# A change to a kernel

A Trainium2 kernel in raw Bass. Each change is traced through the code before it is run; then its result is given, and at the end why.

## The inputs

From the reference program:

~~~python
kernel_name = 'mk_prb_d1_jaxref_r4_b98e42'
~~~

The reference program's inputs, by name, type and shape:

~~~text
L0_attn_x: float32 [1, 4096, 256]
L0_attn_in_proj_w: float32 [1024, 256]
L0_attn_conv_w: float32 [512, 1, 4]
L0_attn_conv_b: float32 [512]
L0_attn_x_proj_w: float32 [48, 512]
L0_attn_dt_proj_w: float32 [512, 16]
L0_attn_dt_proj_b: float32 [512]
L0_attn_A_log: float32 [512, 16]
L0_attn_D_param: float32 [512]
L0_attn_out_proj_w: float32 [256, 512]
L0_ffn_wqkv: float32 [2, 256, 1536]
L0_ffn_q_scale: float32 [2, 64]
L0_ffn_k_scale: float32 [2, 64]
L0_ffn_wo: float32 [2, 512, 256]
L0_ffn_ln_g: float32 [2, 256]
L0_ffn_ln_b: float32 [2, 256]
L0_ffn_w1: float32 [2, 256, 1364]
L0_ffn_b1: float32 [2, 1364]
L0_ffn_w2: float32 [2, 682, 256]
L0_ffn_b2: float32 [2, 256]
~~~

## The kernel

This version passes the check below. Parts that the changes do not touch are left out, as marked.

~~~python
import numpy as np
import concourse.bass as bass
from concourse import mybir
from contextlib import ExitStack
P = 128
TOKENS, D = 4096, 256
T = 512
CHUNKS = TOKENS // T
WIN = 128
NW = T // WIN
FT = D // P
INNER = 512
NJ = INNER // P
STATES = 16
TAPS = 4
# ... lines 16 to 21 left out
NH = -(-HID // P)
LAST = HID - (NH - 1) * P
LAYERS = 2
EPS = 1e-5
UNITS = STATES * NJ
GROUP = 2
# ... lines 28 to 34 stand in the diff
C_CB = C_CW + NJ * TAPS
C_DTB = C_CB + NJ
C_DP = C_DTB + NJ
C_LG = C_DP + NJ
C_LB = C_LG + LAYERS * FT
C_B1A = C_LB + LAYERS * FT
C_B1G = C_B1A + LAYERS * NH
NPAR = C_B1G + LAYERS * NH
PE_ORDER = """
# ... lines 44 to 60 stand in the diff
s(0,1) pT(0,0) s(0,2) turn(q,1) conv(0) turn(k,1) pT(0,1) s(0,3) conv(1) o(0,0) conv(2) pT(0,2) s(1,0)
o(0,1) conv(3) start(0) start(1) pT(0,3) s(1,1) o(0,2) pT(1,0) o(0,3) turn(q,2) s(1,2) pT(1,1) dt(0)
dt(1) dt(2) dt(3) turn(k,2) o(1,0) s(1,3) pT(1,2) o(1,1) dtmax u scan wo(0) scan s(2,0) scan pT(1,3)
s(2,1) o(1,2) scan scan turn(q,3) pT(2,0) o(1,3) s(2,2) scan scan pT(2,1) o(2,0) s(2,3) pT(2,2)
turn(k,3) wo(1) scan o(2,1) stats(0) scan hn(0) s(3,0) scan scan scan pT(2,3) o(2,2) h(0,0) h(0,1) scan
scan h(0,2) h(0,3) scan h(0,4) h(0,5) s(3,1) scan scan pT(3,0) w2(0) scan scan o(2,3) scan turn(q,4)
s(3,2) pT(3,1) scan turn(k,4) o(3,0) scan s(3,3) pT(3,2) o(3,1) scan wo(2) scan s(4,0) pT(3,3) scan
s(4,1) o(3,2) scan scan turn(q,5) pT(4,0) s(4,2) o(3,3) pT(4,1) scan scan s(4,3) o(4,0) scan pT(4,2)
turn(k,5) wo(3) scan o(4,1) stats(1) scan hn(1) scan s(5,0) pT(4,3) scan scan h(1,0) scan h(1,1) scan
h(1,2) o(4,2) h(1,3) scan h(1,4) scan h(1,5) scan scan s(5,1) w2(1) pT(5,0) o(4,3) scan scan scan s(5,2)
turn(q,6) scan turn(k,6) scan pT(5,1) o(5,0) s(5,3) scan pT(5,2) o(5,1) wo(4) scan s(6,0) scan pT(5,3)
o(5,2) s(6,1) scan scan pT(6,0) o(5,3) turn(q,7) s(6,2) scan scan turn(k,7) pT(6,1) wo(5) o(6,0) s(6,3)
pT(6,2) o(6,1) stats(2) scan hn(2) scan s(7,0) pT(6,3) scan scan h(2,0) h(2,1) h(2,2) o(6,2) scan scan
h(2,3) h(2,4) h(2,5) scan s(7,1) pT(7,0) w2(2) scan s(7,2) o(6,3) scan pT(7,1) scan s(7,3) o(7,0)
pT(7,2) scan wo(6) scan scan scan o(7,1) pT(7,3) o(7,2) +norm(0) +xn(0) skip gate o(7,3) +turn(q,0)
+turn(k,0) branch(0) wo(7) stats(3) hn(3) branch(1) h(3,0) +s(0,0) h(3,1) h(3,2) h(3,3) +norm(1) h(3,4)
h(3,5) w2(3) +xn(1)
"""
ACT_ORDER = """
s(0,1) xnT(1) q(1) pT(0,0) s(0,2) in(0) k(1) in(1) pT(0,1) in(2) s(0,3) in(3) heads(1) pT(0,2) s(1,0)
pT(0,3) silu s(1,1) xdbl q(2) pT(1,0) v(1) dt(0) dt(1) s(1,2) pT(1,1) dt(2) dt(3) k(2) oT(0) softplus
s(1,3) pT(1,2) dA dA dA heads(2) dA dA s(2,0) pT(1,3) q(3) s(2,1) pT(2,0) v(2) dA dA s(2,2) oT(1)
pT(2,1) dA k(3) s(2,3) pT(2,2) dA dA heads(3) s(3,0) hT(0) dA pT(2,3) dA dA h(0,0) h(0,1) dA h(0,2)
h(0,3) dA h(0,4) h(0,5) dA s(3,1) dA dA dA x2T(0) pT(3,0) q(4) v(3) dA dA k(4) dA dA s(3,2) pT(3,1)
oT(2) dA s(3,3) pT(3,2) heads(4) dA s(4,0) pT(3,3) dA s(4,1) q(5) pT(4,0) dA dA dA dA v(4) s(4,2) oT(3)
pT(4,1) k(5) dA dA s(4,3) pT(4,2) heads(5) hT(1) dA dA dA dA s(5,0) h(1,0) h(1,1) h(1,2) dA dA h(1,3)
h(1,4) h(1,5) dA dA pT(4,3) dA s(5,1) pT(5,0) dA dA x2T(1) q(6) oT(4) v(5) dA s(5,2) k(6) dA dA dA dA
pT(5,1) s(5,3) pT(5,2) dA heads(6) dA s(6,0) pT(5,3) s(6,1) pT(6,0) q(7) v(6) dA dA oT(5) dA s(6,2) k(7)
pT(6,1) s(6,3) pT(6,2) heads(7) dA dA dA hT(2) s(7,0) pT(6,3) dA h(2,0) h(2,1) h(2,2) dA h(2,3) h(2,4)
h(2,5) dA dA s(7,1) dA dA dA pT(7,0) v(7) s(7,2) pT(7,1) dA oT(6) s(7,3) z(0) z(1) pT(7,2) z(2) pT(7,3)
+xnT(0) z(3) +q(0) +k(0) oT(7) +v(0) hT(3) +heads(0) h(3,0) h(3,1) h(3,2) +s(0,0) h(3,3) h(3,4) h(3,5)
"""
POOL_ORDER = """
halo q(1) turn(q,1) turn(k,1) q(2) silu scan turn(q,2) turn(k,2) scan scan q(3) turn(q,3) scan scan scan
scan turn(k,3) stats(0) scan q(4) scan scan scan scan scan scan scan scan scan scan scan scan turn(q,4)
turn(k,4) scan scan scan scan q(5) scan scan scan scan scan turn(q,5) turn(k,5) scan scan stats(1) scan
scan scan scan scan scan scan q(6) scan scan scan scan scan turn(q,6) scan turn(k,6) scan scan scan scan
scan scan scan q(7) turn(q,7) turn(k,7) stats(2) scan scan outer(0) scan scan scan scan scan scan scan
scan scan scan +norm(0) carry +q(0) scan scan +turn(q,0) +turn(k,0) stats(3) outer(1) +norm(1) scan scan
"""
SP_ORDER = """
# ... lines 102 to 108 stand in the diff
    out = []
    for word in order.split():
        name, _, args = word.lstrip("+").rstrip(")").partition("(")
        out.append((int(word[0] == "+"), name, *(int(a) if a.isdigit() else a for a in args.split(",") if a)))
    return out
def build(nc, io):
# ... lines 115 to 117 left out
    ctx = ExitStack()
    def sb(name, shape, dt=f32):
        return ctx.enter_context(nc.sbuf_tensor(name, shape, dt))
    inw = sb("inw", [P, FT, 2 * INNER])
    xpw = sb("xpw", [P, NJ, XROWS])
    dtw = sb("dtw", [XROWS, INNER])
    outw = sb("outw", [P, NJ, D])
    wo = sb("wo", [P, LAYERS, NJ, D])
    w1 = sb("w1", [P, LAYERS, FT, 2 * HID])
    w2 = sb("w2", [P, LAYERS, NH, D])
    par = sb("par", [P, NPAR])
    qks = sb("qks", [P, LAYERS, 4, DH])
    ident = sb("ident", [P, P])
# ... lines 131 to 136 left out
    xtok = sb("xtok", [P, NW, D])
    tab = sb("tab", [P, 2, 4, DH])
    bc = sb("bc", [P, 2, GROUP, 2, T])
    xnT = sb("xnT", [P, FT, 1 + T])
    xin = sb("xin", [P, NJ, TAPS - 1 + T])
    halo = sb("halo", [P, NJ, TAPS - 1])
    xconv = sb("xconv", [P, NJ, T])
    dt_sb = sb("dt_sb", [P, NJ, T])
    xdbl = sb("xdbl", [XROWS, T])
    dA = sb("dA", [P, DA_RING, T])
    hb = sb("hb", [P, H_RING, T])
    state = sb("state", [P, UNITS])
    X = sb("X", [P, NW, D])
    stats = sb("stats", [P, NW, 2, 6])
    mv = sb("mv", [P, NW, 2])
    rstd = sb("rstd", [P, NW])
    x2T = sb("x2T", [P, FT, 1 + T])
# ... lines 154 to 165 left out
    pT = sb("pT", [P, 2, 4, WIN])
    o_sb = sb("o_sb", [P, HEADS * DH])
    oT = sb("oT", [P, NJ, WIN])
    sh = sb("sh", [P, LAYERS, NW, P])
    stats2 = sb("stats2", [P, 2, 2, 6])
    mv2 = sb("mv2", [P, 2, 2])
    rstd2 = sb("rstd2", [P, 2])
    hn = sb("hn", [P, 2, D])
# ... lines 174 to 189 stand in the diff
    mask0_ready = Signal("mask0_ready", 1)
    tab_loaded = [Signal(f"tab_loaded{s}", D16 * LAYERS * NW // 2) for s in range(2)]
    wqkv_loaded = [Signal(f"w{c}_loaded", D16 * LAYERS) for c in "qkv"]
    bc_stored = Signal("bc_stored", D16)
    bc_loaded = [Signal(f"bc_loaded{s}", D16 * NGROUPS // 2) for s in range(2)]
    shifted = [Signal(f"shifted{w}", D16 * LAYERS) for w in range(NW)]
    carried = [Signal(f"carried{w}", D16 * LAYERS) for w in range(NW)]
    out_stored = [Signal(f"out_stored{h}", D16) for h in range(2)]
    stats_ready = Signal("stats_ready", NW)
    mv_ready = Signal("mv_ready", NW)
    eps_added = Signal("eps_added", 2)
    rstd_ready = Signal("rstd_ready", 2)
    xn_ready = Signal("xn_ready", NW)
    x0_ready = Signal("x0_ready", NW)
    full = [ctx.enter_context(nc.semaphore(f"bank_full{b}")) for b in range(BANKS)]
# ... lines 205 to 209 left out
    conv_step = Signal("conv_step", NJ * (TAPS - 1))
# ... lines 211 to 213 left out
    dtmin_ready = Signal("dtmin_ready", NJ)
    dtexp_ready = Signal("dtexp_ready", NJ)
    dtlog_ready = Signal("dtlog_ready", NJ)
    dt_ready = Signal("dt_ready", NJ)
    u_ready = Signal("u_ready", NJ)
    dA_ready = Signal("dA_ready", UNITS)
    dBx_ready = Signal("dBx_ready", SUMS)
# ... lines 221 to 228 stand in the diff
    branch_added = Signal("branch_added", 2)
    outer_added = Signal("outer_added", 2)
    xnT_carried = Signal("xnT_carried", 1)
    x2T_carried = Signal("x2T_carried", 1)
    NA = LAYERS * NW
# ... lines 234 to 263 left out
    consts_loaded = ctx.enter_context(nc.semaphore("consts_loaded"))
    weights_loaded = ctx.enter_context(nc.semaphore("weights_loaded"))
    memory_set = ctx.enter_context(nc.semaphore("memory_set"))
    casts_done = ctx.enter_context(nc.semaphore("casts_done"))
    a_exp = ctx.enter_context(nc.semaphore("a_exp"))
    a_ready = ctx.enter_context(nc.semaphore("a_ready"))
# ... lines 270 to 273 left out
    for later, stage, *n in stages_of(PE_ORDER):
        if stage == "xnT":
            group(("xnT", n[0]), (xnT_ready, n[0] + 1))
# ... lines 277 to 286 left out
        elif stage == "heads":
# ... lines 288 to 295 left out
        elif stage == "oT":
            group(("oT", n[0]), (oT_ready, n[0] + 1))
        elif stage == "wo":
            group(("wo", n[0]), (x1_ready, n[0] + 1))
        elif stage == "hT":
            group(("hT", n[0]), (hT_ready, FT * (n[0] + 1)))
        elif stage == "h":
            group(("h", *n), (hid_ready, n[0] * NH + n[1] + 1))
        elif stage == "w2":
            group(("w2", n[0]), (x2_ready, n[0] + 1))
        elif stage == "x2T":
            group(("x2T", n[0]), (x2T_ready, n[0] + 1))
# ... lines 308 to 313 left out
    at = {group_: n for n, group_ in enumerate(passes)}
    def bank(it, name):
        return ring[at[it, name] % BANKS]
    def freed(it, name):
        n = at[it, name] - BANKS
        if n < 0:
            return memory_set, N_SET
        before, reader = passes[n]
        sig, count = emptied[reader]
        return sig.at(before, count)
    def done(it, name):
        return full[at[it, name] % BANKS], 1
    def filled(it, name):
        if (it, name) not in at:
# ... lines 328 to 333 stand in the diff
    def heads_of(p):
        first = 4 * (p // 2) + p % 2
        return first, first + 2
    def run_pass(order, of_chunk, c):
# ... lines 338 to 340 left out
    block = ctx.enter_context(nc.Block())
    def prime(eng, signals):
        for s in signals:
            eng.sem_inc(s.sem, s.per_chunk)
# ... lines 345 to 351 stand in the diff
        sp.dma_start(hb[:, 0, :], io["mask"]).then_inc(consts_loaded, D16)
        sp.dma_start(hb[:, 1, 0:2 * WIN], io["mask0"]).then_inc(consts_loaded, D16)
        def stages(it):
            def load_x(h):
                sp.wait_ge(*outer_added.at(it, h - 1))
                sp.sem_inc(passed, 1)
                rows = io["x"][bass.ds(it * T + h * 2 * WIN, 2 * WIN), :]
# ... lines 359 to 363 left out
            def load_wqkv(l, i):
                sp.wait_ge(*filled(it, ("qkv"[i], NW - 1 if l else NA - 1)))
                sp.sem_inc(passed, 1)
                sp.dma_start(wqkv[:, :, i * 512:(i + 1) * 512], io["wqkv"][:, l, :, i * 512:(i + 1) * 512])\
                  .then_inc(wqkv_loaded[i].sem, D16)
            def load_tab(a):
                sp.wait_ge(*tabs_ready.at(it, a - 1))
                sp.sem_inc(passed, 1)
                sp.dma_start(tab[:, a % 2, :, :],
                             io["tab"][bass.ds(it * T + (a % NW) * WIN, WIN), :, :])\
                  .then_inc(tab_loaded[a % 2].sem, D16)
            def load_bc(g):
                sp.wait_ge(*hC_ready.at(it, (g - 1) * NJ))
                sp.sem_inc(passed, 1)
                rows = 2 * GROUP
# ... lines 379 to 381 left out
            def shift(l, w):
                a = l * NW + w
                sp.wait_ge(*x1_ready.at(it, a + 1))
                sp.sem_inc(passed, 1)
                sp.wait_ge(*hn_ready.at(it, hn_reads(l, w)))
                sp.sem_inc(passed, 1)
                sp.dma_start(sh[1:P, l, w, :], X[0:P - 1, w, P:D]).then_inc(shifted[w].sem, D16)
                sp.wait_ge(*hn_ready.at(it, hn_carry(l, w)))
                sp.sem_inc(passed, 1)
                sp.dma_start(sh[0:1, l, (w + 1) % NW, :], X[P - 1:P, w, P:D]).then_inc(carried[w].sem, D16)
            def hn_reads(l, w):
                return 4 * (l * 2 + w // 2) + 4 - hn_ready.per_chunk
            def hn_carry(l, w):
                if w == NW - 1:
                    return 4 * (l * 2) + 4
                return hn_reads(l, w + 1)
            def store_bc():
                sp.wait_ge(*xdbl_ready.at(it, 1))
                sp.sem_inc(passed, 1)
                sp.wait_ge(*bc_loaded[0].at(it, 0))
                sp.sem_inc(passed, 1)
                sp.wait_ge(*bc_loaded[1].at(it, 0))
                sp.sem_inc(passed, 1)
                sp.dma_start(scratch, xdbl[0:2 * STATES, :]).then_inc(bc_stored.sem, D16)
                sp.wait_ge(*bc_stored.at(it, D16))
                sp.sem_inc(passed, 1)
# ... lines 408 to 410 left out
            def scan_step():
                scans[0] += 1
                g, rest = divmod(scans[0] - 2, GROUP * NJ)
                if rest == 0 and 0 < g < NGROUPS - 1:
                    load_bc(g + 1)
            def projected(i, a):
                if i == 1 and 1 <= a < NA - 1:
# ... lines 418 to 423 stand in the diff
                    sp.sem_inc(passed, 1)
                else:
                    sp.wait_ge(*x2_ready.at(it, NF))
                    sp.sem_inc(passed, 1)
                rows = io["out"][bass.ds(it * T + h * 2 * WIN, 2 * WIN), :]
                sp.dma_start(rows.rearrange("(w p) d -> p w d", p=P), X[:, 2 * h:2 * h + 2, :])\
# ... lines 430 to 436 stand in the diff
            sp.dma_start(wqkv[:, :, i * 512:(i + 1) * 512], io["wqkv"][:, 0, :, i * 512:(i + 1) * 512])\
              .then_inc(wqkv_loaded[i].sem, D16)
        for dst, src in [(inw, io["inw"]), (xpw, io["xpw"]), (wo, io["wo"]), (w1, io["w1"]), (w2, io["w2"]),
                         (outw, io["outw"])]:
            sp.dma_start(dst[tuple(slice(None) for _ in dst.shape)], src).then_inc(weights_loaded, D16)
        sp.dma_start(dtw[2 * STATES:XROWS, :], io["dtw"]).then_inc(weights_loaded, D16)
        sp.wait_ge(memory_set, N_SET)
        for c in range(0, CHUNKS):
            run_pass(SP_ORDER, of_chunk, c)
        sp.wait_ge(*out_stored[0].at(CHUNKS - 1, D16))
        sp.wait_ge(*out_stored[1].at(CHUNKS - 1, D16))
# ... lines 448 to 454 stand in the diff
                    x2_ready])
        dve.wait_ge(consts_loaded, N_CONST * D16)
        dve.wait_ge(memory_set, N_SET)
        dve.tensor_copy(mask[:, :, :], hb[:, 0, :].rearrange("p (s k) -> p s k", s=2)).then_inc(casts_done, 1)
        dve.tensor_copy(mask0[:, :], hb[:, 1, 0:2 * WIN]).then_inc(casts_done, 1)
        dve.tensor_copy(identb[:, :], ident[:, :]).then_inc(casts_done, 1)
        dve.wait_ge(casts_done, 3)
        def stages(it):
            def u_of(j):
                return xin[:, j, TAPS - 1:]
            def dBx(m):
                g, j, _ = unit(2 * m)
                if m % NJ == 0:
                    dve.wait_ge(*bc_loaded[g % 2].at(it, D16 * (g // 2 + 1)))
# ... lines 469 to 474 stand in the diff
                dve.tensor_tensor(hb[:, slot:slot + 2, :], u_pair, bc[:, g % 2, :, 0, :], ALU.mult)\
                   .then_inc(dBx_ready.sem, 1)
            def scan(k):
                dve.wait_ge(*dA_ready.at(it, k + 1))
                dve.wait_ge(*dBx_ready.at(it, k // 2 + 1))
                dve.wait_ge(*state_saved.at(it, k + 1 - UNITS))
                dve.tensor_tensor_scan(hb[:, k % H_RING, :], dA[:, k % DA_RING, :], hb[:, k % H_RING, :],
                                       state[:, k:k + 1], ALU.mult, ALU.add).then_inc(h_ready.sem, 1)
            def hC(m):
                g, _, _ = unit(2 * m)
                dve.wait_ge(*h_ready.at(it, 2 * m + 2))
# ... lines 486 to 504 stand in the diff
                        hC(k // 2 - 1)
                    at_unit[0] += 1
            def norm(h):
                dve.wait_ge(*x_loaded[h].at(it, D16))
                for w in (2 * h, 2 * h + 1):
                    dve.wait_ge(*mv_ready.at(it, w + 1 - NW))
                    dve.bn_stats(stats[:, w, 0, :], xtok[:, w, :]).then_inc(stats_ready.sem, 1)
                for w in (2 * h, 2 * h + 1):
                    dve.wait_ge(*stats_ready.at(it, w + 1))
                    dve.wait_ge(*xn_ready.at(it, w + 1 - NW))
                    dve.wait_ge(*x0_ready.at(it, w + 1 - NW))
                    dve.sem_inc(passed, 1)
                    dve.bn_aggr(mv[:, w, :], stats[:, w, 0, :]).then_inc(mv_ready.sem, 1)
            def normalized(out, w):
                return dve.tensor_scalar(out, xtok[:, w, :], mv[:, w, 0:1], rstd[:, w:w + 1], ALU.subtract, ALU.mult)
            def xn(h):
                dve.wait_ge(*rstd_ready.at(it, h + 1))
                dve.wait_ge(*hid_ready.at(it - 1, NH * (NF - 1 + h)))
                for w in (2 * h, 2 * h + 1):
                    if h == 0:
                        dve.wait_ge(*filled(it - 1, ("hT", NF - 2)))
                    else:
                        dve.wait_ge(*filled(it - 1, ("hT", NF - 1)))
                    normalized(hn[:, w % 2, :], w).then_inc(xn_ready.sem, 1)
            def start(h):
                dve.wait_ge(*rstd_ready.at(it, h + 1))
                dve.wait_ge(*out_stored[h].at(it, 0))
                for w in (2 * h, 2 * h + 1):
                    normalized(X[:, w, :], w).then_inc(x0_ready.sem, 1)
            def conv(j):
                dve.wait_ge(*tap0_ready.at(it, j + 1))
                for k in range(1, TAPS):
                    if k > 1:
                        dve.wait_ge(*conv_step.at(it, j * (TAPS - 1) + k - 1))
                    dve.scalar_tensor_tensor(xconv[:, j, :], xin[:, j, k:k + T],
                                             par[:, C_CW + j * TAPS + k:C_CW + j * TAPS + k + 1],
# ... lines 541 to 547 stand in the diff
                    dve.wait_ge(*dtlog_ready.at(it, j + 1))
                    dve.tensor_tensor(dt_sb[:, j, :], dt_sb[:, j, :], dA[:, j, :], ALU.max)\
                       .then_inc(dt_ready.sem, 1)
            def u():
                dve.wait_ge(*halo_saved.at(it, 1))
                for j in range(NJ):
                    dve.wait_ge(*dt_ready.at(it, j + 1))
                    dve.wait_ge(*xconv_ready.at(it, j + 1))
                    dve.tensor_tensor(u_of(j), dt_sb[:, j, :], xconv[:, j, :], ALU.mult).then_inc(u_ready.sem, 1)
            def rotate(name, a):
# ... lines 558 to 561 left out
                dve.tensor_reduce(ssum[:, i * HEADS:(i + 1) * HEADS], sq[:, i, :].rearrange("p (h d) -> p h d", d=DH),
                                  AX.X, ALU.add).then_inc(ssum_ready.sem, 1)
# ... lines 564 to 571 left out
                dve.tensor_tensor(out[:, :, 0:DH // 2], src[:, :, DH // 2:DH], lo, ALU.mult)
                dve.tensor_tensor(out[:, :, DH // 2:DH], src[:, :, 0:DH // 2], hi, ALU.mult)\
                   .then_inc(sine_ready.sem, 1)
                dve.wait_ge(*ssum_ready.at(it, n + 1))
                dve.tensor_tensor(sq[:, i, :].rearrange("p (h d) -> p h d", d=DH), src, cos, ALU.mult)\
# ... lines 577 to 588 left out
            def head_out(a, p):
# ... lines 590 to 592 left out
                if p == 0:
                    dve.wait_ge(*filled(it if a else it - 1, ("oT", (a - 1) % NA)))
# ... lines 595 to 599 left out
            def add_attention(a):
                l, w = divmod(a, NW)
                dve.wait_ge(*filled(it, ("wo", a)))
                if l:
                    dve.wait_ge(*x2_ready.at(it, w // 2 + 1))
                else:
                    dve.wait_ge(*x0_ready.at(it, w + 1))
                dve.tensor_tensor(X[:, w, :], bank(it, ("wo", a))[:, 0:D], X[:, w, :], ALU.add)\
                   .then_inc(x1_ready.sem, 1)
            def shifted_stats(f):
                l, half = divmod(f, 2)
                for v in range(2):
                    w = 2 * half + v
                    dve.wait_ge(*x1_ready.at(it, l * NW + w + 1))
# ... lines 614 to 616 left out
                    dve.wait_ge(*carried[(w - 1) % NW].at(it, D16 * (l + 1) - (0 if w else D16 * LAYERS)))
                    dve.bn_stats(stats2[:, v, 1, :], sh[:, l, w, :]).then_inc(stats2_ready.sem, 1)
                for v in range(2):
                    dve.wait_ge(*stats2_ready.at(it, 4 * f + 2 * v + 2))
                    dve.wait_ge(*hn_ready.at(it, 4 * f))
                    dve.sem_inc(passed, 1)
                    dve.bn_aggr(mv2[:, v, :], stats2[:, v, :, :].rearrange("p a b -> p (a b)"))\
                       .then_inc(mv2_ready.sem, 1)
            def normalize(f):
# ... lines 626 to 628 left out
                if f == NF - 1:
                    dve.wait_ge(*filled(it + 1, ("xnT", 0)))
                elif f == 0:
                    dve.wait_ge(*filled(it, ("xnT", 1)))
                for v in range(2):
                    w = 2 * half + v
                    for ft, src in ((0, X[:, w, 0:P]), (1, sh[:, l, w, :])):
                        dve.tensor_scalar(hn[:, v, ft * P:(ft + 1) * P], src, mv2[:, v, 0:1], rstd2[:, v:v + 1],
                                          ALU.subtract, ALU.mult).then_inc(hn_ready.sem, 1)
            def hidden(f, i):
# ... lines 639 to 643 left out
                dve.scalar_tensor_tensor(hid[0:rows, i, :], bank(it, ("h", f, i))[0:rows, 0:2 * WIN],
                                         par[0:rows, b1a:b1a + 1], gel[0:rows, i % 2, :], ALU.add, ALU.mult)\
                   .then_inc(hid_ready.sem, 1)
            def add_feed(f):
                l, half = divmod(f, 2)
                dve.wait_ge(*filled(it, ("w2", f)))
                for w in (2 * half, 2 * half + 1):
                    dve.wait_ge(*shifted[w].at(it, D16 * (l + 1)))
                    dve.wait_ge(*carried[w].at(it, D16 * (l + 1)))
# ... lines 653 to 655 left out
                if f == NF - 1:
                    dve.wait_ge(*branch_added.at(it, 2))
                dve.tensor_tensor(X[:, 2 * half:2 * half + 2, :],
                                  bank(it, ("w2", f))[:, :].rearrange("p (w d) -> p w d", w=2),
# ... lines 660 to 668 stand in the diff
                    dve.wait_ge(*silu_ready.at(it, j + 1))
                    dve.tensor_tensor(xconv[:, j, :], xconv[:, j, :], dt_sb[:, j, :], ALU.mult).then_inc(gated.sem, 1)
            def add_mamba(h):
                if h == 0:
# ... lines 673 to 676 left out
                dve.tensor_tensor(X[:, 2 * h:2 * h + 2, :], bank(it, ("out", h))[:, :].rearrange("p (w d) -> p w d", w=2),
                                  X[:, 2 * h:2 * h + 2, :], ALU.add).then_inc(branch_added.sem, 1)
            return {"norm": norm, "xn": xn, "start": start, "conv": conv, "dt": clip, "dtmax": softplus,
                    "u": u, "scan": fill,
                    "turn": rotate, "s": row_max, "pT": invert, "o": head_out,
                    "wo": add_attention, "stats": shifted_stats, "hn": normalize, "h": hidden, "w2": add_feed,
# ... lines 683 to 687 left out
    def _(act):
        prime(act, [xnT_ready, xin_ready, tap0_ready, xconv_ready, xdbl_ready, dtv_ready, dtexp_ready,
# ... lines 690 to 697 left out
        def stages(it):
            at_unit = [0]
            def fill(count=1):
                for _ in range(count):
                    k = at_unit[0]
                    g, j, i = unit(k)
# ... lines 704 to 713 stand in the diff
            def xnT_out(h):
                act.wait_ge(*xnT_carried.at(it, 0))
                act.wait_ge(*filled(it, ("xnT", h)))
                act.activation(xnT[:, :, 1 + h * 256:1 + (h + 1) * 256],
                               bank(it, ("xnT", h))[:, :].rearrange("p (f t) -> p f t", f=FT), ACT.Copy)\
                   .then_inc(xnT_ready.sem, 1)
            def conv_input(j):
                if j == 0:
                    act.wait_ge(*halo_ready.at(it, 1))
                    act.wait_ge(*hC_ready.at(it, 0))
# ... lines 724 to 727 left out
                act.activation(xconv[:, j, :], xin[:, j, 0:T], ACT.Identity,
                               bias=par[:, C_CB + j:C_CB + j + 1],
                               scale=par[:, C_CW + j * TAPS:C_CW + j * TAPS + 1]).then_inc(tap0_ready.sem, 1)
            def silu():
                for j in range(NJ):
                    act.wait_ge(*conv_step.at(it, (j + 1) * (TAPS - 1)))
# ... lines 734 to 743 left out
            def softplus():
                for j in range(NJ):
                    act.wait_ge(*dtmin_ready.at(it, j + 1))
                    act.activation(dA[:, j, :], dA[:, j, :], ACT.Exp).then_inc(dtexp_ready.sem, 1)
                for j in range(NJ):
                    act.wait_ge(*dtexp_ready.at(it, j + 1))
                    act.activation(dA[:, j, :], dA[:, j, :], ACT.Ln, bias=1.0).then_inc(dtlog_ready.sem, 1)
# ... lines 751 to 755 left out
            def heads_out(a):
                l, w = divmod(a, NW)
# ... lines 758 to 783 left out
            def oT_out(a):
                act.wait_ge(*filled(it, ("oT", a)))
                act.activation(oT[:, :, :], bank(it, ("oT", a))[:, :].rearrange("p (a t) -> p a t", a=NJ), ACT.Copy)\
                   .then_inc(oT_ready.sem, 1)
            def hT_out(f):
                l = f // 2
                act.wait_ge(*filled(it, ("hT", f)))
                for ft in range(FT):
                    act.activation(hT[:, ft, :], bank(it, ("hT", f))[:, ft * 256:(ft + 1) * 256], ACT.Identity,
# ... lines 793 to 803 left out
            def x2T_out(half):
                act.wait_ge(*filled(it, ("x2T", half)))
                act.wait_ge(*x2T_carried.at(it, 0))
                act.activation(x2T[:, :, 1 + half * 256:1 + (half + 1) * 256],
                               bank(it, ("x2T", half))[:, :].rearrange("p (f t) -> p f t", f=FT), ACT.Copy)\
                   .then_inc(x2T_ready.sem, 1)
            def z_gate(j):
                act.wait_ge(*dA_ready.at(it, UNITS))
                act.wait_ge(*filled(it, ("z", j)))
                act.activation(dt_sb[:, j, :], bank(it, ("z", j))[:, :], ACT.Silu).then_inc(silu_ready.sem, 1)
            return {"xnT": xnT_out, "in": conv_input, "silu": silu, "xdbl": xdbl_out, "dt": dt_out,
                    "softplus": softplus, "q": lambda a: square(0, "q", a), "k": lambda a: square(1, "k", a),
                    "heads": heads_out, "v": v_out, "s": exps, "pT": pT_out, "oT": oT_out, "hT": hT_out,
                    "h": gelu, "x2T": x2T_out, "z": z_gate, "dA": fill}
# ... lines 818 to 821 left out
    def _(pool):
        for t in (xnT, x2T, state, halo, V, kT, sh):
            pool.memset(t[tuple(slice(None) for _ in t.shape)], 0.0).then_inc(memory_set, 1)
        pool.memset(powers[:, :], -0.5).then_inc(memory_set, 1)
        pool.memset(hid[:, :, :], 1.0).then_inc(memory_set, 1)
        prime(pool, [eps_added, rstd_ready, halo_ready, halo_saved, state_saved, outer_added,
# ... lines 828 to 831 left out
        def stages(it):
            at_unit = [0]
            def fill(count=1):
                for _ in range(count):
                    k = at_unit[0] - 1
                    if k >= 0:
# ... lines 838 to 844 stand in the diff
                pool.sem_inc(passed, 1)
                pool.tensor_copy(xin[:, :, 0:TAPS - 1], halo[:, :, :]).then_inc(halo_ready.sem, 1)
            def rstd_of_x(h):
                part = slice(2 * h, 2 * h + 2)
                pool.wait_ge(*mv_ready.at(it, 2 * h + 2))
                pool.wait_ge(*xn_ready.at(it, 2 * h + 2 - NW))
                pool.wait_ge(*x0_ready.at(it, 2 * h + 2 - NW))
                pool.sem_inc(passed, 1)
                pool.tensor_scalar(rstd[:, part], mv[:, part, 1], EPS, None, ALU.add).then_inc(eps_added.sem, 1)
                pool.wait_ge(*eps_added.at(it, h + 1))
                pool.sem_inc(passed, 1)
                pool.tensor_tensor(rstd[:, part], rstd[:, part], powers[:, 0:2], ALU.pow).then_inc(rstd_ready.sem, 1)
            def save_halo():
                pool.wait_ge(*xin_ready.at(it, NJ))
                pool.wait_ge(*halo_ready.at(it, 1))
                pool.sem_inc(passed, 1)
                pool.tensor_copy(halo[:, :, :], xin[:, :, T:T + TAPS - 1]).then_inc(halo_saved.sem, 1)
            def scale_tables(a):
                pool.wait_ge(*tab_loaded[a % 2].at(it, D16 * (a // 2 + 1)))
                pool.wait_ge(*rotary_ready.at(it, 2 * a))
                pool.sem_inc(passed, 1)
                pool.tensor_tensor(tabs[:, :, :], tab[:, a % 2, :, :], qks[:, a // NW, :, :], ALU.mult)\
                    .then_inc(tabs_ready.sem, 1)
            def scale_heads(name, a):
# ... lines 869 to 872 left out
                pool.sem_inc(passed, 1)
                pool.tensor_scalar(rnorm[:, part], ssum[:, part], 1e-24, None, ALU.max).then_inc(ssum_clipped.sem, 1)
                pool.wait_ge(*ssum_clipped.at(it, n + 1))
                pool.sem_inc(passed, 1)
# ... lines 877 to 879 left out
                pool.sem_inc(passed, 1)
                pool.tensor_tensor(rot[:, i, :], rot[:, i, :], sq[:, i, :], ALU.add).then_inc(rot_ready.sem, 1)
                pool.wait_ge(*rot_ready.at(it, n + 1))
                pool.wait_ge(*rnorm_ready.at(it, n + 1))
                pool.sem_inc(passed, 1)
                r = rot[:, i, :].rearrange("p (h d) -> p h d", d=DH)
                pool.tensor_tensor(r, r, rnorm[:, part].unsqueeze(2).to_broadcast([P, HEADS, DH]), ALU.mult)\
                    .then_inc(normed.sem, 1)
            def rstd_of(f):
                pool.wait_ge(*mv2_ready.at(it, 2 * f + 2))
                pool.wait_ge(*hn_ready.at(it, 4 * f))
                pool.sem_inc(passed, 1)
                pool.tensor_scalar(rstd2[:, :], mv2[:, :, 1], EPS, None, ALU.add).then_inc(eps2_added.sem, 1)
                pool.wait_ge(*eps2_added.at(it, f + 1))
                pool.sem_inc(passed, 1)
                pool.tensor_tensor(rstd2[:, :], rstd2[:, :], powers[:, 0:2], ALU.pow).then_inc(rstd2_ready.sem, 1)
            def add_outer(h):
                pool.wait_ge(*hn_ready.at(it, 4 * (NF - 2 + h) + 4))
                for w in (2 * h, 2 * h + 1):
                    pool.wait_ge(*shifted[w].at(it, D16 * LAYERS))
                    pool.wait_ge(*carried[w].at(it, D16 * LAYERS))
                pool.sem_inc(passed, 1)
                pool.tensor_tensor(X[:, 2 * h:2 * h + 2, :], X[:, 2 * h:2 * h + 2, :], xtok[:, 2 * h:2 * h + 2, :],
                                   ALU.add).then_inc(outer_added.sem, 1)
            def carry():
                pool.wait_ge(*filled(it, ("z", NJ - 1)))
                pool.sem_inc(passed, 1)
                pool.tensor_copy(xnT[:, 1, 0:1], xnT[:, 1, T:T + 1]).then_inc(xnT_carried.sem, 1)
                pool.wait_ge(*filled(it, ("v", NA - 1)))
                pool.sem_inc(passed, 1)
                pool.tensor_copy(x2T[:, 1, 0:1], x2T[:, 1, T:T + 1]).then_inc(x2T_carried.sem, 1)
                pool.wait_ge(*probs_ready.at(it, HEADS * (NW + 1)))
                pool.sem_inc(passed, 1)
                pool.tensor_copy(mask0[:, :], mask[:, 0, :]).then_inc(mask0_ready.sem, 1)
            def keep_state():
                if at_unit[0] <= UNITS:
                    fill()
            return {"halo": load_halo, "norm": rstd_of_x, "silu": save_halo, "q": scale_tables,
                    "turn": scale_heads, "stats": rstd_of, "scan": keep_state, "outer": add_outer,
                    "carry": carry}
        of_chunk = [stages(c) for c in range(CHUNKS)]
        for c in range(-1, CHUNKS):
# ... lines 922 to 943 stand in the diff
                m.then_inc(*done(it, name))
            def blocks_of(t, first):
                return [t[:, first + v, ft * P:(ft + 1) * P] for ft in range(FT) for v in range(2)]
            def flip_xn(h):
                pe.wait_ge(*xn_ready.at(it, 2 * h + 2))
                pe.wait_ge(*freed(it, ("xnT", h)))
                flip(("xnT", h), blocks_of(hn, 0))
            def in_proj(name, j, col):
                pe.wait_ge(*freed(it, (name, j)))
                pe.wait_ge(*xnT_ready.at(it, 2))
                for ft in range(FT):
                    m = pe.matmul(bank(it, (name, j))[:, :], inw[:, ft, col:col + P], xnT[:, ft, 1:1 + T],
                                  start=(ft == 0), stop=(ft == FT - 1))
                m.then_inc(*done(it, (name, j)))
# ... lines 958 to 969 left out
            def project(i, a):
                l, w = divmod(a, NW)
# ... lines 972 to 978 left out
                for ft in range(FT):
                    off = w * WIN + (1 - ft)
                    m = pe.matmul(bank(it, name)[:, :], (x2T if l else xnT)[:, ft, off:off + WIN],
                                  wqkv[:, ft, i * 512:(i + 1) * 512], start=(ft == 0), stop=(ft == FT - 1))
                m.then_inc(*done(it, name))
            def heads(a):
                for i, name in ((1, "kT"), (0, "qT")):
                    pe.wait_ge(*normed.at(it, 2 * a + i + 1))
                    pe.wait_ge(*freed(it, (name, a)))
                    flip((name, a), [rot[:, i, p * P:(p + 1) * P] for p in range(PAIRS)])
            def scores(a, p):
                l, w = divmod(a, NW)
# ... lines 991 to 1020 left out
            def flip_out(a):
                pe.wait_ge(*o_ready.at(it, (a + 1) * PAIRS))
                pe.wait_ge(*freed(it, ("oT", a)))
                flip(("oT", a), [o_sb[:, k * P:(k + 1) * P] for k in range(NJ)])
            def attention_out(a):
                pe.wait_ge(*oT_ready.at(it, a + 1))
                pe.wait_ge(*freed(it, ("wo", a)))
                for k in range(NJ):
                    m = pe.matmul(bank(it, ("wo", a))[:, 0:D], oT[:, k, :], wo[:, a // NW, k, :],
                                  start=(k == 0), stop=(k == NJ - 1))
                m.then_inc(*done(it, ("wo", a)))
            def flip_hn(f):
                pe.wait_ge(*hn_ready.at(it, 4 * f + 4))
                pe.wait_ge(*freed(it, ("hT", f)))
                flip(("hT", f), blocks_of(hn, 0))
            def hidden(f, i):
# ... lines 1037 to 1039 left out
                for part in range(2):
                    for ft in range(FT):
                        col = part * HID + i * P
                        m = pe.matmul(bank(it, ("h", f, i))[0:rows, part * 256:(part + 1) * 256],
                                      w1[:, f // 2, ft, col:col + rows], hT[:, ft, :], start=(ft == 0), stop=(ft == FT - 1))
                m.then_inc(*done(it, ("h", f, i)))
            def feed_out(f):
                pe.wait_ge(*freed(it, ("w2", f)))
                for v in range(2):
                    for i in range(NH):
# ... lines 1050 to 1052 left out
                        m = pe.matmul(bank(it, ("w2", f))[:, v * D:(v + 1) * D], hid[0:rows, i, v * WIN:(v + 1) * WIN],
                                      w2[0:rows, f // 2, i, :], start=(i == 0), stop=(i == NH - 1))
                m.then_inc(*done(it, ("w2", f)))
            def flip_x2(half):
                pe.wait_ge(*x2_ready.at(it, half + 1))
                pe.wait_ge(*freed(it, ("x2T", half)))
                flip(("x2T", half), blocks_of(X, 2 * half))
            def out_proj(h):
# ... lines 1061 to 1065 left out
                                      xconv[:, j, (2 * h + v) * WIN:(2 * h + v + 1) * WIN], outw[:, j, :],
                                      start=(j == 0), stop=(j == NJ - 1))
                m.then_inc(*done(it, ("out", h)))
            return {"xnT": flip_xn, "in": lambda j: in_proj("xin", j, j * P), "xdbl": x_dbl, "dt": dt_proj,
# ... lines 1070 to 1076 stand in the diff
        for c in range(0, CHUNKS):
            run_pass(PE_ORDER, of_chunk, c)
    ctx.close()
N_CONST, N_WEIGHTS, N_SET = 5, 7, 9
def constants():
# ... lines 1082 to 1084 left out
    t = np.arange(TOKENS + T, dtype=f)
# ... lines 1086 to 1102 left out
    return {"tab": np.ascontiguousarray(tab.astype(f)), "mask": mask, "mask0": mask0, "ident": eye}
def kernel(L0_attn_x, L0_attn_in_proj_w, L0_attn_conv_w, L0_attn_conv_b, L0_attn_x_proj_w, L0_attn_dt_proj_w,
# ... lines 1105 to 1113 left out
    ssm = xp[RANK:].reshape(2, STATES, INNER).transpose(1, 0, 2).reshape(2 * STATES, INNER)
# ... lines 1115 to 1121 left out
    def cols(a, n):
        return np.asarray(a).reshape(n, P).T
    par = np.concatenate([
        tiles(L0_attn_A_log, NJ).reshape(P, -1),
        tiles(np.asarray(L0_attn_conv_w).reshape(INNER, TAPS), NJ).reshape(P, -1),
# ... lines 1127 to 1153 left out
~~~

## The check

Each version is built for the chip and then run in the instruction-level simulator with its race detector on. The run must end, and the outputs must be finite and agree with the reference within bounds. A version can fail by a data race, a semaphore race, a deadlock, NaN or inf, wrong values, a read of memory that it has not written, or a refusal by the build. The simulator fills memory that was never written with NaN and refuses most reads of bytes that still belong to an earlier tile.

## Change 1, to the kernel above

~~~diff
--- before.py
+++ after.py
@@ -28,7 +28,7 @@
 NGROUPS = STATES // GROUP
 DA_RING, H_RING = 6, 4
 SUMS = UNITS // GROUP
-BANKS = 4
+BANKS = 8
 NEG = -1e30
 C_ALOG = 0
 C_CW = C_ALOG + NJ * STATES
@@ -44,17 +44,17 @@
 s(0,1) xnT(1) pT(0,0) q(1) s(0,2) in(0) in(1) pT(0,1) k(1) in(2) s(0,3) in(3) o(0,0) pT(0,2) heads(1)
 s(1,0) pT(0,3) o(0,1) o(0,2) s(1,1) o(0,3) xdbl pT(1,0) q(2) dt(0) v(1) dt(1) s(1,2) pT(1,1) dt(2) dt(3)
 k(2) oT(0) o(1,0) s(1,3) o(1,1) pT(1,2) wo(0) heads(2) s(2,0) pT(1,3) o(1,2) s(2,1) pT(2,0) q(3) v(2)
-sum o(1,3) s(2,2) oT(1) pT(2,1) s(2,3) o(2,0) k(3) wo(1) o(2,1) sum pT(2,2) heads(3) s(3,0) pT(2,3) sum
-hT(0) o(2,2) h(0,0) h(0,1) sum h(0,2) h(0,3) h(0,4) h(0,5) sum s(3,1) w2(0) sum x2T(0) pT(3,0) o(2,3)
-v(3) q(4) sum s(3,2) k(4) sum pT(3,1) sum o(3,0) oT(2) s(3,3) o(3,1) wo(2) pT(3,2) heads(4) sum s(4,0)
-pT(3,3) s(4,1) pT(4,0) o(3,2) v(4) q(5) sum sum s(4,2) o(3,3) pT(4,1) oT(3) o(4,0) s(4,3) k(5) sum
-pT(4,2) wo(3) o(4,1) heads(5) s(5,0) hT(1) sum sum h(1,0) h(1,1) h(1,2) sum h(1,3) o(4,2) h(1,4) sum
-pT(4,3) h(1,5) w2(1) s(5,1) pT(5,0) o(4,3) sum x2T(1) oT(4) v(5) q(6) s(5,2) sum k(6) sum sum pT(5,1)
-o(5,0) s(5,3) pT(5,2) wo(4) o(5,1) heads(6) sum s(6,0) o(5,2) pT(5,3) s(6,1) o(5,3) v(6) pT(6,0) q(7)
-sum sum s(6,2) oT(5) pT(6,1) k(7) o(6,0) s(6,3) wo(5) pT(6,2) o(6,1) heads(7) sum s(7,0) pT(6,3) hT(2)
-sum h(2,0) h(2,1) h(2,2) o(6,2) h(2,3) h(2,4) h(2,5) w2(2) s(7,1) sum o(6,3) pT(7,0) sum s(7,2) v(7)
-pT(7,1) sum o(7,0) s(7,3) oT(6) z(0) wo(6) z(1) o(7,1) pT(7,2) sum sum o(7,2) z(2) pT(7,3) z(3) +xnT(0)
-sum o(7,3) +q(0) +k(0) oT(7) out(0) wo(7) +v(0) out(1) hT(3) +heads(0) h(3,0) h(3,1) h(3,2) +s(0,0)
+ o(1,3) s(2,2) oT(1) pT(2,1) s(2,3) o(2,0) k(3) wo(1) o(2,1) pT(2,2) heads(3) s(3,0) pT(2,3)
+hT(0) o(2,2) h(0,0) h(0,1) h(0,2) h(0,3) h(0,4) h(0,5) s(3,1) w2(0) x2T(0) pT(3,0) o(2,3)
+v(3) q(4) s(3,2) k(4) pT(3,1) o(3,0) oT(2) s(3,3) o(3,1) wo(2) pT(3,2) heads(4) s(4,0)
+pT(3,3) s(4,1) pT(4,0) o(3,2) v(4) q(5) s(4,2) o(3,3) pT(4,1) oT(3) o(4,0) s(4,3) k(5)
+pT(4,2) wo(3) o(4,1) heads(5) s(5,0) hT(1) h(1,0) h(1,1) h(1,2) h(1,3) o(4,2) h(1,4)
+pT(4,3) h(1,5) w2(1) s(5,1) pT(5,0) o(4,3) x2T(1) oT(4) v(5) q(6) s(5,2) k(6) pT(5,1)
+o(5,0) s(5,3) pT(5,2) wo(4) o(5,1) heads(6) s(6,0) o(5,2) pT(5,3) s(6,1) o(5,3) v(6) pT(6,0) q(7)
+ s(6,2) oT(5) pT(6,1) k(7) o(6,0) s(6,3) wo(5) pT(6,2) o(6,1) heads(7) s(7,0) pT(6,3) hT(2)
+ h(2,0) h(2,1) h(2,2) o(6,2) h(2,3) h(2,4) h(2,5) w2(2) s(7,1) o(6,3) pT(7,0) s(7,2) v(7)
+pT(7,1) o(7,0) s(7,3) oT(6) z(0) wo(6) z(1) o(7,1) pT(7,2) o(7,2) z(2) pT(7,3) z(3) +xnT(0)
+ o(7,3) +q(0) +k(0) oT(7) out(0) wo(7) +v(0) out(1) hT(3) +heads(0) h(3,0) h(3,1) h(3,2) +s(0,0)
 h(3,3) h(3,4) h(3,5) w2(3)
 """
 DVE_ORDER = """
@@ -102,7 +102,7 @@
 k(1) xdbl k(2) wo(0) q(3) scan scan k(3) scan scan scan scan scan scan wo(1) scan scan scan v(3) scan
 scan scan scan scan scan scan scan scan scan k(4) scan scan scan scan scan scan wo(2) scan k(5) wo(3)
 scan scan scan k(6) scan scan scan scan scan scan scan scan scan scan scan scan scan scan scan wo(4)
-q(7) scan scan scan scan scan scan scan scan scan scan k(7) wo(5) v(7) wo(6) scan scan +x(0) wo(7) scan
+q(7) scan scan scan scan scan scan scan scan scan scan k(7) wo(5) v(7) wo(6) scan scan +x(0) y wo(7) scan
 store(0) scan scan scan scan scan scan scan scan +x(1) store(1)
 """
 def stages_of(order):
@@ -174,16 +174,17 @@
     hT = sb("hT", [P, FT, 2 * WIN])
     gel = hn
     hid = sb("hid", [P, NH, 2 * WIN])
+    ysum = nc.dram_tensor("ysum", [2, NJ, P, GROUP * T], f32, kind="Internal").ap()
     scratch = nc.dram_tensor("bc_rows", [2 * STATES, T], f32, kind="Internal").ap()
-    ybank = [ctx.enter_context(nc.psum_tensor(f"ysum{j}", [P, T], f32)) for j in range(NJ)]
     ring = [ctx.enter_context(nc.psum_tensor(f"ring{b}", [P, T], f32)) for b in range(BANKS)]
     class Signal:
-        def __init__(self, name, per_chunk):
+        def __init__(self, name, per_chunk, primed=1):
             self.sem = ctx.enter_context(nc.semaphore(name))
             self.per_chunk = per_chunk
+            self.primed = primed
         def at(self, chunk, count):
             assert -self.per_chunk < count <= self.per_chunk, (self.sem, count)
-            return self.sem, (chunk + 1) * self.per_chunk + count
+            return self.sem, (chunk + self.primed) * self.per_chunk + count
     passed = ctx.enter_context(nc.semaphore("passed"))
     D16 = 16
     x_loaded = [Signal(f"x_loaded{h}", D16) for h in range(2)]
@@ -221,8 +222,9 @@
     h_ready = Signal("h_ready", UNITS)
     state_saved = Signal("state_saved", UNITS)
     hC_ready = Signal("hC_ready", SUMS)
-    pair_added = Signal("pair_added", SUMS)
-    summed = Signal("summed", SUMS)
+    accumulated = [Signal(f"accumulated{j}", D16 * NGROUPS, primed=0) for j in range(NJ)]
+    y_loaded = [Signal(f"y_loaded{j}", D16) for j in range(NJ)]
+    y_added = Signal("y_added", NJ)
     silu_ready = Signal("silu_ready", NJ)
     skip_added = Signal("skip_added", NJ)
     gated = Signal("gated", NJ)
@@ -328,6 +330,8 @@
             return memory_set, N_SET
         n = at[it, name]
         return full[n % BANKS], n // BANKS + 1
+    def y_of(j):
+        return hb[:, 2 * j:2 * j + 2, :] if j < 2 else dA[:, 2 * j - 4:2 * j - 2, :]
     def unit(k):
         g, rest = divmod(k, GROUP * NJ)
         return g, rest // GROUP, rest % GROUP
@@ -345,7 +349,7 @@
     @block.sync
     def _(sp):
         prime(sp, [*x_loaded, *tab_loaded, *wqkv_loaded, bc_stored, *bc_loaded, *shifted,
-                   *carried, *out_stored])
+                   *carried, *out_stored, *y_loaded])
         early_ones = [(ident, io["ident"]), (par, io["par"]), (qks, io["qks"])]
         for dst, src in early_ones:
             sp.dma_start(dst[tuple(slice(None) for _ in dst.shape)], src).then_inc(consts_loaded, D16)
@@ -418,6 +422,22 @@
                     load_tab(a + 1)
                 if a % NW == NW - 1 and it * NA + a < CHUNKS * NA - 1:
                     load_wqkv(1 - a // NW, i)
+            def load_y():
+                for j in range(NJ):
+                    sp.wait_ge(*accumulated[j].at(it, D16 * NGROUPS))
+                    sp.sem_inc(passed, 1)
+                    if j >= 2:
+                        sp.wait_ge(*h_ready.at(it, UNITS))
+                    else:
+                        sp.wait_ge(*hC_ready.at(it, SUMS))
+                    sp.sem_inc(passed, 1)
+                    for jj in range(2, NJ):
+                        sp.wait_ge(*accumulated[jj].at(it, D16 * NGROUPS))
+                        sp.sem_inc(passed, 1)
+                    sp.wait_ge(*state_saved.at(it, UNITS))
+                    sp.sem_inc(passed, 1)
+                    sp.dma_start(y_of(j).rearrange("p n t -> p (n t)"), ysum[it % 2, j, :, :])\
+                      .then_inc(y_loaded[j].sem, D16)
             def store(h):
                 if h == 0:
                     sp.wait_ge(*branch_added.at(it, 1))
@@ -430,7 +450,7 @@
                   .then_inc(out_stored[h].sem, D16)
             return {"x": load_x, "xdbl": store_bc, "scan": scan_step, "q": lambda a: projected(0, a),
                     "k": lambda a: projected(1, a), "v": lambda a: projected(2, a),
-                    "wo": lambda a: shift(a // NW, a % NW), "store": store}
+                    "wo": lambda a: shift(a // NW, a % NW), "store": store, "y": load_y}
         of_chunk = [stages(c) for c in range(CHUNKS)]
         run_pass(SP_ORDER, of_chunk, -1)
         for i in range(3):
@@ -448,7 +468,7 @@
         sp.wait_ge(*bc_stored.at(CHUNKS - 1, D16))
     @block.vector
     def _(dve):
-        prime(dve, [pair_added, dtmin_ready, stats_ready, mv_ready, xn_ready, x0_ready, conv_step, dt_ready,
+        prime(dve, [y_added, dtmin_ready, stats_ready, mv_ready, xn_ready, x0_ready, conv_step, dt_ready,
                     u_ready, sine_ready, hn_ready, dBx_ready, h_ready,
                     hC_ready, skip_added, gated, branch_added, ssum_ready, rotary_ready,
                     nmax_ready, rinv_ready, o_ready, x1_ready, stats2_ready, mv2_ready, hid_ready,
@@ -469,6 +489,8 @@
                 if g == 0:
                     dve.wait_ge(*u_ready.at(it, j + 1))
                 dve.wait_ge(*hC_ready.at(it, m - 1))
+                if m < 2:
+                    dve.wait_ge(*skip_added.at(it, 0))
                 dve.wait_ge(*state_saved.at(it, 2 * m - 2))
                 slot = 2 * m % H_RING
                 u_pair = xin[:, j:j + 1, TAPS - 1:].to_broadcast([P, GROUP, T])
@@ -486,19 +508,12 @@
                 slot, out = 2 * m % H_RING, 2 * m % DA_RING
                 dve.tensor_tensor(dA[:, out:out + 2, :], hb[:, slot:slot + 2, :], bc[:, g % 2, :, 1, :],
                                   ALU.mult).then_inc(hC_ready.sem, 1)
-            def add_pair(m):
-                dve.wait_ge(*hC_ready.at(it, m + 1))
-                slot = (2 * m + 1) % DA_RING
-                dve.tensor_tensor(dA[:, slot, :], dA[:, 2 * m % DA_RING, :], dA[:, slot, :], ALU.add)\
-                   .then_inc(pair_added.sem, 1)
             at_unit = [0]
             def fill(count=1):
                 for _ in range(count):
                     k = at_unit[0]
                     if 0 <= k - 1 < UNITS:
                         scan(k - 1)
-                    if k % 2 == 0 and k >= 4:
-                        add_pair(k // 2 - 2)
                     if k % 2 == 0 and k < UNITS:
                         dBx(k // 2)
                     if k % 2 and 1 <= k // 2 <= SUMS:
@@ -541,7 +556,7 @@
                                              xconv[:, j, :], ALU.mult, ALU.add).then_inc(conv_step.sem, 1)
             def clip(j):
                 dve.wait_ge(*dtv_ready.at(it, j + 1))
-                dve.wait_ge(*summed.at(it, 0))
+                dve.wait_ge(*y_added.at(it, 0))
                 dve.tensor_scalar(dA[:, j, :], dt_sb[:, j, :], 40.0, None, ALU.min).then_inc(dtmin_ready.sem, 1)
             def softplus():
                 for j in range(NJ):
@@ -660,9 +675,13 @@
                                   X[:, 2 * half:2 * half + 2, :], ALU.add).then_inc(x2_ready.sem, 1)
             def skip():
                 for j in range(NJ):
-                    dve.wait_ge(*summed.at(it, SUMS - NJ + j + 1))
+                    dve.wait_ge(*y_loaded[j].at(it, D16))
+                    y = y_of(j)
+                    dve.tensor_tensor(y[:, 0, :], y[:, 0, :], y[:, 1, :], ALU.add).then_inc(y_added.sem, 1)
+                for j in range(NJ):
+                    dve.wait_ge(*y_added.at(it, j + 1))
                     dve.scalar_tensor_tensor(xconv[:, j, :], xconv[:, j, :], par[:, C_DP + j:C_DP + j + 1],
-                                             ybank[j][:, :], ALU.mult, ALU.add).then_inc(skip_added.sem, 1)
+                                             y_of(j)[:, 0, :], ALU.mult, ALU.add).then_inc(skip_added.sem, 1)
             def gate():
                 for j in range(NJ):
                     dve.wait_ge(*skip_added.at(it, j + 1))
@@ -704,10 +723,11 @@
                     n = g * GROUP + i
                     if g == 0:
                         act.wait_ge(*dt_ready.at(it, max(j, min(k, NJ - 1)) + 1))
-                    if i:
-                        act.wait_ge(*summed.at(it, (k - DA_RING) // 2 + 1))
+                    if k >= DA_RING:
+                        gb, jb, _ = unit(k - DA_RING)
+                        act.wait_ge(*accumulated[jb].at(it, D16 * (gb + 1)))
                     else:
-                        act.wait_ge(*pair_added.at(it, (k - DA_RING) // 2 + 1))
+                        act.wait_ge(*skip_added.at(it, 0))
                     act.activation(dA[:, k % DA_RING, :], dt_sb[:, j, :], ACT.Exp,
                                    scale=amat[:, j * STATES + n:j * STATES + n + 1]).then_inc(dA_ready.sem, 1)
                     at_unit[0] += 1
@@ -838,7 +858,24 @@
                         pool.wait_ge(*h_ready.at(it, k + 1))
                         pool.sem_inc(passed, 1)
                         pool.tensor_copy(state[:, k:k + 1], hb[:, k % H_RING, T - 1:T]).then_inc(state_saved.sem, 1)
+                    if k % 2 and k >= 3:
+                        accumulate(k // 2 - 1)
+                    if k == UNITS - 1:
+                        accumulate(SUMS - 1)
                     at_unit[0] += 1
+            def accumulate(m):
+                g, j, _ = unit(2 * m)
+                out = 2 * m % DA_RING
+                pool.wait_ge(*hC_ready.at(it, m + 1))
+                pool.sem_inc(passed, 1)
+                if g:
+                    pool.wait_ge(*accumulated[j].at(it, D16 * g))
+                    pool.sem_inc(passed, 1)
+                else:
+                    pool.wait_ge(*y_loaded[j].at(it - 1, 0))
+                    pool.sem_inc(passed, 1)
+                pool.dma_start(ysum[it % 2, j, :, :], dA[:, out:out + 2, :].rearrange("p n t -> p (n t)"),
+                               accum_op=ALU.add if g else ALU.bypass).then_inc(accumulated[j].sem, D16)
             def load_halo():
                 pool.wait_ge(*halo_saved.at(it, 0))
                 pool.wait_ge(*hC_ready.at(it, 0))
@@ -922,22 +959,10 @@
             run_pass(POOL_ORDER, of_chunk, c)
     @block.tensor
     def _(pe):
-        prime(pe, [summed])
         pe.wait_ge(consts_loaded, N_CONST * D16)
         pe.wait_ge(memory_set, N_SET)
         pe.wait_ge(casts_done, 3)
         def stages(it):
-            at_unit = [0]
-            def fill(count=1):
-                for _ in range(count):
-                    m = at_unit[0]
-                    g, j, _ = unit(2 * m)
-                    pe.wait_ge(*pair_added.at(it, m + 1))
-                    if g == 0:
-                        pe.wait_ge(*skip_added.at(it, j + 1 - NJ))
-                    pe.matmul(ybank[j][:, :], ident[:, :], dA[:, (2 * m + 1) % DA_RING, :], start=(g == 0),
-                              stop=(g == NGROUPS - 1)).then_inc(summed.sem, 1)
-                    at_unit[0] += 1
             def flip(name, src):
                 for b, block_ in enumerate(src):
                     m = pe.transpose(bank(it, name)[:, b * P:(b + 1) * P], block_, ident[:, :])
@@ -1070,7 +1095,7 @@
                     "q": lambda a: project(0, a), "k": lambda a: project(1, a), "v": lambda a: project(2, a),
                     "heads": heads, "s": scores, "pT": flip_probs, "o": head_out, "oT": flip_out,
                     "wo": attention_out, "hT": flip_hn, "h": hidden, "w2": feed_out, "x2T": flip_x2,
-                    "z": lambda j: in_proj("z", j, INNER + j * P), "out": out_proj, "sum": fill}
+                    "z": lambda j: in_proj("z", j, INNER + j * P), "out": out_proj}
         of_chunk = [stages(c) for c in range(CHUNKS)]
         run_pass(PE_ORDER, of_chunk, -1)
         pe.wait_ge(weights_loaded, N_WEIGHTS * D16)
~~~

### Trace

1. Hunks in order:
   - `BANKS` 4→8, PSUM ring.
   - PE_ORDER loses every `sum`; SP_ORDER gains `y` after `+x(0)`.
   - DRAM `ysum` [2,4,P,1024] added, `ybank` removed. `Signal` gains `primed`.
   - `pair_added` and `summed` go; `accumulated[j]` (unprimed, 128 per chunk), `y_loaded[j]` and `y_added` come. `y_of` is added.
   - SP primes `y_loaded` and gains `load_y`.
   - DVE primes `y_added`; `dBx` gains a `skip_added` wait; `add_pair` goes; `clip` waits on `y_added`; `skip` adds pairs.
   - ACT `fill` waits on `accumulated` or `skip_added`.
   - Pool gains `accumulate`.
   - PE `fill` goes.

2. PSUM. `ring` holds 8 × [P,512] fp32 = 8 × 2 KiB = 16 KiB, exactly the 8 banks, and `ybank` is gone. `full[n % BANKS], n // BANKS + 1` and `at[it, name] - BANKS` all use the same constant. The first 8 passes wait `memory_set`; pass 8 waits for the reader of pass 0. The removed PE block waited only on `pair_added` and `skip_added`, for `ybank` and `dA`. No visible tile used those waits. Waits in unprinted lines are not judged.

3. Counts: UNITS 64, SUMS 32, NGROUPS 8. `accumulated[j]` is unprimed, so at(it, 16g) = 128·it + 16g; trip g=1 of chunk 0 waits 16, one DMA. `y_loaded[j]` is primed 16; DVE waits at(0,16) = 32. Pool waits at(it-1,0) = 16·it: 0 in chunk 0, 16 (the prime) in chunk 1, 32 (load 0 landed) in chunk 2. That matches `ysum[it % 2]`.

4. Can two DMAs share one count in flight? Within j, `if g:` makes Pool wait the full previous count before the next accumulate. The Trainium skill's DMA page states that an accumulate beside another access loses data unless the semaphore is awaited; it is awaited. Across chunks, g=0 waits `hC_ready`, behind `dBx` and `skip_added.at(it, 0)`, behind `y_loaded`, behind all of `accumulated`. Closed.

5. dA ring. `accumulate(m)` reads slots 2m%6 and the next: m=0 slots 0,1; m=15 slots 0,1; m=31 slots 2,3. ACT k=6 takes `unit(0)`, g 0, j 0, count 16: m=0 landed. k=33 maps to 27, m=13, j=1, g=3, count 64: correct. k=63 maps to 57, m=28, j=0, g=7, count 128. For k<6 the wait is the previous chunk's skips, whose `y_loaded` implies every old accumulate ended. `clip` waits all four old `y_added`; the later reads in `skip` were awaited by `gate`. `hC` overwrites the pair its scans read after `h_ready`.

6. Does `load_y` overwrite a live tile? j=0,1 fill hb 0–3: `hC_ready` at SUMS and `state_saved` at UNITS cover DVE and Pool readers. j=2 fills dA 0,1, last read by m=30 (j=2); j=3 fills dA 2,3, last read by m=31 (j=3) and m=28 (j=0). All these counts are awaited, plus `h_ready` at UNITS. Next-chunk `dBx` m=0,1 waits old skips. Closed by these lines.

7. First writer of `ysum`: g=0 uses `ALU.bypass` and covers [P,1024]; g>0 adds. The load reads the same [P,1024]. `skip` adds the two halves, waits `y_added`, then reads `y_of(j)[:, 0, :]`. The sum over 16 states is complete. Accumulation is issued from Pool, as the DMA page demands; `y_of` is SBUF, and the plain load is on SP. Legal.

8. Pool trips. k runs −1..63. `accumulate(k // 2 - 1)` gives k=3 → 0, k=35 → 16, k=63 → 30, and then `accumulate(31)`. All 32 once, and each `hC(m)` wait has a DVE tick 2m+3 that needs no later Pool trip.

9. Does Pool reach trip 65 before something that needs `skip`? POOL_ORDER scans by line: 6, 14, 12, 16, 12, then 3 before `+norm(0)`, making 63, and 2 more after `+q(0)`, making 65. `stats(3)` and `outer(1)`, which need DVE work after `skip`, stand behind trip 65. Before it, `carry` needs z(3), v(7) and probabilities up to a=4; `+norm(0)` needs DVE `+norm(0)`, ahead of `skip`. `+q(0)` needs a table load whose issue line is not printed; `+x(0)` stands before `y`. z(3) may need ACT to empty z(0), hence dA_ready 64, hence m=28, issued at trip 61, before `carry`. No cycle.

10. New ACT→Pool dependence in mid chunk. With P Pool trips done, ACT may issue 2·⌊(P−5)/2⌋+8 dA (6 at the start).
   - turn(q,3): P=3, limit 6, ACT has 5 before q(3).
   - turn(k,3): P=7, limit 10, 8 before k(3).
   - turn(k,4): P=20, limit 22, 21 needed.
   - turn(k,5): P=29, limit 32, 30 needed.
   - turn(k,6): P=44, limit 46, 44 needed.
   - turn(k,7): P=51, limit 54, 53 needed.
   - outer(0): P=53, limit 56; hn(2) needs oT(5) at 52.
   
   DVE scans are already held by `state_saved` at 2m−2, no looser than this limit. Tight, but no cycle.

11. SP. The last `load_bc(7)` comes at scan token 50; about 61 precede `y`, so the bc ring is fed. `wo(7)` and `store` follow `y`, and nothing ahead of trip 65 visibly needs them. PE reaches z(3) and v(7) before `out(0)`; `+xnT(0)` uses `+xn(0)`, ahead of `skip`.

12. Weighing. The riskiest new access is the load into hb/dA over ring slots, closed by `hC_ready`, `state_saved` and all `accumulated` waits. The narrowest place is Pool order against ACT's dA, which has one or more trips to spare. The remaining risk lies in unprinted lines, such as orderings that the 4-bank ring may have supplied. The forecast is a pass.

Verdict before the run: it passes the check (chance of passing: 79 in 100).

### Result

The version passed the check. It also gave the right result on a Trainium2 chip.

## Why change 1 passed

A near version deadlocked:

~~~text
DeadlockException: Deadlock detected!
simulate(): machine quiescent with 14 timeline(s) still parked — deadlock:
  Core 0: DVE waits for SP, SP waits for DVE.
  Core 0: DVE is stuck at I-2869 (TensorTensor, kernel.py:680): y_loaded0 (Sem159) is 16 and must be >= 32. SP I-256 (DMACopy, kernel.py:439) would add 16, but comes 10 instructions after I-239, where SP is stuck; 7 more instructions would add to it.
  Core 0: SP is stuck at I-239 (EventSemaphore, just before kernel.py:392): x1_ready (Sem189) is 15 and must be >= 16. DVE I-2924 (TensorTensor, kernel.py:62
~~~

From that version to this one:

~~~diff
--- before.py
+++ after.py
@@ -103,6 +103,6 @@
 scan scan scan scan scan scan scan scan scan k(4) scan scan scan scan scan scan wo(2) scan k(5) wo(3)
 scan scan scan k(6) scan scan scan scan scan scan scan scan scan scan scan scan scan scan scan wo(4)
-q(7) scan scan scan scan scan scan scan scan scan scan k(7) wo(5) v(7) wo(6) scan scan +x(0) wo(7) scan
-y store(0) scan scan scan scan scan scan scan scan +x(1) store(1)
+q(7) scan scan scan scan scan scan scan scan scan scan k(7) wo(5) v(7) wo(6) scan scan +x(0) y wo(7) scan
+store(0) scan scan scan scan scan scan scan scan +x(1) store(1)
 """
 def stages_of(order):
~~~

The easiest place to break was the position of the load inside one in-order queue. In DVE_ORDER `skip` and `gate` stand before `wo(7)`, and `skip` opens with `dve.wait_ge(*y_loaded[j].at(it, D16))`: 32 in chunk 0, where the prime gives 16. In SP_ORDER `wo(7)` is `shift(1, 3)`, which opens with `x1_ready.at(it, a + 1)`: 8 + 8 = 16. The prime plus `wo(0)` to `wo(6)` gives 15, and DVE adds the last one only after `skip`. SP must therefore issue `y` first, and `+x(0) y wo(7)` does that.

The near version had `wo(7) scan`, then `y store(0)`. Its message shows that cycle: DVE at I-2869 with `y_loaded0` 16 of 32, and SP at I-239 with `x1_ready` 15 of 16, ahead of the load I-256. The missing increment, I-2924, is likely the `add_attention` of `wo(7)`; its line is cut off. The rule comes from the code and the message.

In the passing order, the waits inside `load_y` need scans, state saves and accumulates, none of which needs `wo(7)`. The overwrite of `hb` and `dA` is held by `hC_ready`, `h_ready`, `state_saved` and `accumulated`. Each accumulating DMA waits for the previous one on its rows, as the Trainium skill's DMA page requires.

The trace in hindsight. The forecast was right. Steps 4 to 6 closed the data hazards. Step 11 came closest to the deciding place, noting that "wo(7) and store follow y", but it tested only what Pool's trip 65 needs. It did not set DVE's `skip` before DVE's `wo(7)`, the order that makes the placement necessary. Its "about 61" is also too high: the printed SP_ORDER has about 58 `scan` tokens before `y`, which is still past token 50, so its conclusion on `load_bc(7)` stands. Step 12 is false in "one or more trips to spare": at turn(k,7) 53 dA are needed, 51 trips allow 54, but 50 allow 2·22 + 8 = 52, so no trip is spare. Its "narrowest place" also passes over the order of `y` and `wo(7)`. Steps 2 and 9 left doubts on unprinted lines: waits lost with the smaller ring, and the table load. The simulator pass settles these for the check; the chip run gave the right result.

To carry over. When a change puts a DMA that another engine awaits into an in-order issue list, compare its place with every neighbouring entry that waits on that engine, and check that none ahead of it needs work the engine does only after the DMA.
